# A change to a kernel

A Trainium2 kernel in raw Bass. Each change is traced through the code before it is run; then its result is given, and at the end why.

## The kernel

This version passes the check below. Parts that the changes do not touch are left out, as marked.

~~~python
from contextlib import ExitStack
import concourse.bass as bass
from concourse import mybir
import numpy as np
ALU = mybir.AluOpType
ACT = mybir.ActivationFunctionType
AX = mybir.AxisListType
F32 = mybir.dt.float32
F32R = mybir.dt.float32r
F16 = mybir.dt.float16
BF16 = mybir.dt.bfloat16
B, L, D = 8, 375, 64
NPAIR = B // 2
KSIZE = 32
LOUT = L - KSIZE + 1
NF = L // 2 + 1
S = NF + 1
XCH = 3
XROWS = L // XCH
H = 8
# ... lines 21 to 23 left out
TT = ((0, 128), (128, 128), (256, 88))
NT = len(TT)
# ... lines 26 to 29 left out
NCH = NKEY * NKEY // 128
# ... lines 31 to 47 left out
NWT = _at
BIAS = {n: i for i, n in enumerate(("bq1", "bk1", "bv1", "bo1", "g1", "b1", "fb1a", "fb1b", "fb2", "g2", "b2",
                                    "bq2", "bk2", "bv2", "bo2"))}
NBIAS = len(BIAS)
def audio_tower(nc, consts, xrows, xcols, weights, biases, pkw, wq, wo, tables, out):
    with ExitStack() as ctx:
        def sb(name, shape, dt=F32):
            return ctx.enter_context(nc.sbuf_tensor(name, shape, dt))
        ps = ctx.enter_context(nc.psum_tensor("ps", [128, 8, 512], F32))
        hT = sb("hT", [128, NPAIR, LOUT])
        cst = sb("cst", [128, NCONST])
        wts = sb("wts", [128, NWT])
        bia = sb("bia", [128, NBIAS])
        epst = sb("epst", [128, 1])
        x2T = sb("x2T", [128, NPAIR, LOUT])
        def const(name):
            return cst[:, CONST[name][0]:CONST[name][1]]
        def weight(name):
            return wts[:, WT[name][0]:WT[name][1]]
        def bias(name):
            return bia[:, BIAS[name]:BIAS[name] + 1]
        token_mixer(nc, ps, hT, const, weight, bias, epst, cst, wts, bia, consts, xrows, xcols, weights, biases)
        retention(nc, ps, hT, x2T, epst, const, weight)
        product_key_attention(nc, ps, hT, x2T, const, pkw, wq, wo, tables, out)
def token_mixer(nc, ps, hT, const, weight, bias, epst, cst, wts, bia, consts, xrows, xcols, weights, biases):
    with ExitStack() as ctx:
        def sb(name, shape, dt=F32):
            return ctx.enter_context(nc.sbuf_tensor(name, shape, dt))
        def sem(name):
            return ctx.enter_context(nc.semaphore(name))
        xr = sb("xr", [XROWS, XCH, B * D])
        xT = sb("xT", [128, NPAIR, L])
# ... lines 80 to 90 left out
        P = sb("P", [95, 4, 4, S])
        Z = sb("Z", [95, 4, 4])
# ... lines 93 to 112 left out
        s_const, s_dft, s_sel, s_x, s_xT, s_w = sem("s_const"), sem("s_dft"), sem("s_sel"), sem("s_x"), sem("s_xT"), sem("s_w")
# ... lines 114 to 132 left out
        with nc.Block() as block:
# ... lines 134 to 147 left out
            def _(pool):
# ... lines 149 to 154 left out
                def feed_values(par, p):
                    for kt, (k0, kn) in enumerate(QT):
                        blocks = vz[0:kn, par, kt, :].rearrange("p (h x) -> p h x", h=H)
                        for b2 in range(2):
                            c0 = 64 * b2
# ... lines 160 to 183 left out
            def _(pe):
# ... lines 185 to 219 left out
                def turn_probabilities(k, t):
                    hf, n = t % 2, QT[t // 4][1]
                    pe.wait_ge(pn_ready, k + 1)
                    pe.wait_ge(pt0_ready, k + 1)
                    pe.wait_ge(pt1_ready, k + 1)
                    for j in range(4):
                        for kt, (k0, kn) in enumerate(QT):
                            mm = nc.tensor.transpose(ps[0:kn, 4 + kt, 95 * j:95 * j + n],
                                                     P[0:n, t % 4, j, k0:k0 + kn], const("eye")[0:n, 0:n])
                    mm.then_inc(ptr_done, 1)
                def values(k, par, t):
# ... lines 231 to 234 left out
                    for j in range(4):
                        for kt, (k0, kn) in enumerate(QT):
                            at = 128 * (4 * hf + j) + 64 * b2
# ... lines 238 to 273 left out
                for b2 in range(2):
                    for hf in range(2):
                        for g in range(2):
                            if b2 == 0 and hf == 0:
                                pe.wait_ge(ln_done, g + 1)
                            bank = (4 * b2 + 2 * hf + g + 4) % 8
# ... lines 280 to 318 left out
            def _(act):
# ... lines 320 to 340 left out
                def exponentials(t):
                    hf, n = t % 2, QT[t // 4][1]
                    for j in range(4):
                        a = nc.scalar.activation(P[0:n, t % 4, j, :], ps[0:n, 2 * hf + j // 2, (j % 2) * S:(j % 2 + 1) * S],
                                                 ACT.Exp, bias=ebias[0:n, hf, j:j + 1], scale=DH ** -0.5,
                                                 accum_out=Z[0:n, t % 4, j:j + 1])
# ... lines 347 to 350 left out
                with act.Fori(0, NPAIR) as p:
                    def copy_turned(t):
                        act.wait_ge(ptr_done, 8 * p + t + 1)
                        nc.scalar.activation(PT[:, t % 2, 1, :], ps[0:95, 5, 0:380], ACT.Copy).then_inc(pt1_ready, 1)
# ... lines 355 to 370 left out
                for k in range(8):
                    b2, hf, g = k // 4, (k // 2) % 2, k % 2
                    act.wait_ge(ff1_mm, k + 1)
                    nc.scalar.activation(hff[:, b2, hf, 2 * S * g:2 * S * (g + 1)], ps[:, (k + 4) % 8, 0:2 * S], ACT.Relu,
                                         bias=bias(("fb1a", "fb1b")[hf])).then_inc(relu_done, 1)
# ... lines 376 to 384 left out
                nc.scalar.activation(s2[:, :], ps[:, 7, 0:S], ACT.Exp, bias=m2[:, 1:2], scale=DH ** -0.5,
                                     accum_out=z2[:, 0:1]).then_inc(soft2, 1)
# ... lines 387 to 391 left out
            def _(dve):
# ... lines 393 to 433 left out
                with dve.Fori(0, NPAIR // 2) as pp:
                    for par in range(2):
                        p = pp * 2 + par
                        def copy_turned(t):
                            dve.wait_ge(ptr_done, 8 * p + t + 1)
                            V.tensor_copy(PT[:, t % 2, 0, :], ps[0:95, 4, 0:380]).then_inc(pt0_ready, 1)
# ... lines 440 to 516 left out
def retention(nc, ps, hT, x2T, epst, const, weight):
    with ExitStack() as ctx:
        def sb(name, shape, dt=F32):
            return ctx.enter_context(nc.sbuf_tensor(name, shape, dt))
        def sem(name):
            return ctx.enter_context(nc.semaphore(name))
# ... lines 523 to 538 left out
        with nc.Block() as block:
# ... lines 540 to 625 left out
            def _(dve):
# ... lines 627 to 642 left out
                def decay(b):
                    for t, (t0, n) in enumerate(TT):
# ... lines 645 to 647 left out
                        V.tensor_tensor(dec[0:n, b % 2, t, 0:LOUT - t0], ps[0:n, 3 * (b % 2) + t, 0:LOUT - t0],
                                        const("decay")[0:n, 0:LOUT - t0], ALU.mult).then_inc(dec_ready, 1)
                def add(b):
                    rows = slice(64 * (b % 2), 64 * (b % 2) + 64)
                    dve.wait_ge(ret_mm, b + 1)
                    V.tensor_tensor(hT[rows, b // 2, :], hT[rows, b // 2, :], ps[rows, 6 + b % 2, 0:LOUT], ALU.add).then_inc(ret_done, 1)
# ... lines 654 to 659 left out
def product_key_attention(nc, ps, hT, x2T, const, pkw, wq, wo, tables, out):
    with ExitStack() as ctx:
        def sb(name, shape, dt=F32):
            return ctx.enter_context(nc.sbuf_tensor("k_" + name, shape, dt))
        def sem(name):
            return ctx.enter_context(nc.semaphore("k_" + name))
        NDC = NCH // 2
        WINDOW = (0, 2, 3, 1)
        STEPS = 6 + 6 + 6 + 2 + 1 + 3 + 3 + 3
        SPLIT = (1, 3)
        SPLITS = [d for d in range(NDC) if d % 4 in SPLIT]
        NSPLIT = len(SPLITS)
        NPART = 2 * NSPLIT // 8
        FIRST_ROW = (2, 6)
        RING, SPLIT_RING = 8, 4
        LEAD = 5
        MID0, MID1 = 6, 7
# ... lines 677 to 679 left out
        wqh = sb("wqh", [64, 2, D])
        wos = sb("wos", [64, H, D])
        pkw_sb = sb("pkw_sb", [DKEY, H, 128])
        pkw0 = const("dft")[0:DKEY, 0:128 * H].rearrange("p (h x) -> p h x", h=H)
        wf = sb("wf", [64, H + 1, 2, NKEY])
        sel = sb("sel", [128, 2, 8, 128], F16)
        eye16 = sb("eye16", [128, 128], F16)
# ... lines 687 to 693 stand in the diff
        cand = sb("cand", [128, NT, NCAND])
        rc = sb("rc", [128, NT, NCAND])
        fin = sb("fin", [128, NT, TOPK])
        small = sb("small", [128, 5, NT])
        MX, AM, LOW, DT, EDT = range(5)
        off = sb("off", [128, NT])
        ecs = sb("ecs", [128, NT, NCAND])
        zs = sb("zs", [128, NT])
# ... lines 702 to 712 left out
        P = sb("P", [128, NT, LOUT])
        nmax = sb("nmax", [128, NT])
        zz = sb("zz", [128, NT])
        rz = sb("rz", [128, NT])
        PT = sb("PT", [128, NT, LOUT])
        s_tab, tab_high_ready, tab_low_ready = [sem("s_tab0"), sem("s_tab1")], sem("tab_high_ready"), sem("tab_low_ready")
        high_done, low_done = sem("high_done"), sem("low_done")
# ... lines 720 to 725 stand in the diff
        a_ready, clamped, low_step, high_ready, x_mm, x_ready = (
            sem("a_ready"), sem("clamped"), sem("low_step"), sem("high_ready"), sem("x_mm"), sem("x_ready"))
        log_mm, e_done, w_done, main_done = sem("log_mm"), sem("e_done"), sem("w_done"), sem("main_done")
        gains_mm, gains_ready, kv_ready, vw_mm, vw_ready, q_mm, qT_ready = (
            sem("gains_mm"), sem("gains_ready"), sem("kv_ready"), sem("vw_mm"), sem("vw_ready"), sem("q_mm"), sem("qT_ready"))
        s_mm, nmax_done, p_done, rz_ready, pn_ready, pt_mm, pt_ready, pt1_ready = (
            sem("s_mm"), sem("nmax_done"), sem("p_done"), sem("prz_ready"), sem("pn_ready"), sem("ppt_mm"),
            sem("ppt_ready"), sem("pt1_ready"))
        y_mm, y_done = sem("y_mm"), sem("y_done")
        AHEAD = {q_mm: 1, gain_ready: 1, main_done: 8, y_done: 1}
        def ahead(s):
            return AHEAD[s]
        def wait_alone(eng, s, value):
            eng.wait_ge(s, value)
            eng.sem_inc(passed, 1)
# ... lines 741 to 745 left out
        def part_of(t, slot, pair, half):
            if isinstance(pair, int):
                at = (2 * pair + half) * NPART
# ... lines 749 to 755 left out
        def score_area(t, pj):
            return ((4 + pj, 0), (4 + pj, 128), (MID1, 0))[t]
        def rounds(eng, body):
            with eng.Fori(0, H // 2) as hh:
                for slot in range(2):
                    body.head(hh, slot)
                    with eng.Fori(0, NPAIR) as pair:
                        for par in range(2):
                            g = hh * 8 + pair + 4 * slot
                            i = hh * 16 + pair * 2 + (8 * slot + par)
                            body.item(i, slot, par, g, pair)
        with nc.Block() as block:
            @block.sync
            def _(sync):
                def load(slot, head):
                    if isinstance(head, int):
                        t, q = tables[head], wq[:, head, :]
                    else:
                        t = tables[bass.ds(head, 1)].rearrange("a p c d -> p (a c) d")
                        q = wq[:, bass.ds(head, 1), :].rearrange("p a d -> p (a d)")
                    sync.dma_start(tab[:, slot, :, :], t).then_inc(s_tab[slot], 16)
                    sync.dma_start(wqh[:, slot, :], q).then_inc(s_tab[slot], 16)
                for s, n in AHEAD.items():
                    sync.sem_inc(s, n)
                sync.dma_start(const("dft")[0:DKEY, 0:128 * H], pkw[:, 0:128 * H]).then_inc(s_load, 16)
# ... lines 781 to 803 stand in the diff
                        pe.wait_ge(low_step, n + 1)
                        pe.wait_ge(sim_ready, n + 2)
                    else:
                        pe.wait_ge(x_ready, 2 * n + 1)
                    bank = ps[:, MID0, :].bitcast(F16)
                    for k in range(2):
                        for t, (t0, m) in enumerate(TT):
                            mm = tr_(bank[:, LOUT * k + t0:LOUT * k + t0 + m],
# ... lines 812 to 818 left out
                def table_sum(i, slot, par, d):
                    sums = ps[:, 4 + par, 0:LOUT]
                    if d not in SPLITS:
                        at = 8 * WINDOW[d // 4] + 2 * (d % 4)
                        pe.wait_ge(w_done, i * NDC + (d + 1))
# ... lines 824 to 826 left out
                    else:
                        q = split_at(d)
                        at = 2 * (WINDOW[d // 4] * len(SPLIT) + SPLIT.index(d % 4))
# ... lines 830 to 835 left out
                        for k in range(2):
                            mm = mm_(sums, tab_high[:, slot, at + k, :], W_low[:, q % SPLIT_RING, k, :], start=False,
                                     stop=(d == NDC - 1 and k == 1))
                    mm.then_inc(main_done, 1)
                def spread_gains(i, pj):
                    pe.wait_ge(y_done, i + ahead(y_done))
                    pe.wait_ge(gain_ready, i + ahead(gain_ready))
                    for t, (t0, m) in enumerate(TT):
                        mm = tr_(ps[:, MID1, t0:t0 + m], gain[0:m, pj, t:t + 1].to_broadcast([m, 128]), eye[0:m, 0:m])
# ... lines 845 to 851 stand in the diff
                    for t, (t0, m) in enumerate(TT):
                        mm = mm_(ps[0:m, MID1, 64 * t:64 * t + 64], kv[0:64, t0:t0 + m], rhs, start=True, stop=True)
                    mm.then_inc(vw_mm, 1)
                def attention_scores(i, pj, last=False):
                    if not last:
                        pe.wait_ge(qT_ready, i + 1)
                    wait_alone(pe, vw_ready, i + 1)
                    for t, (t0, m) in enumerate(TT):
                        keys = t0 + m
                        bank, c0 = score_area(t, pj)
                        mm_(ps[0:m, bank, c0:c0 + keys], qT[64:128, pj, t0:t0 + m], kv[64:128, 0:keys], start=True, stop=False)
# ... lines 863 to 869 stand in the diff
                            if t >= kt:
                                mm = tr_(ps[0:kn, bank, c0 + t0 - k0:c0 + t0 - k0 + m], P[0:m, t, k0:k0 + kn], eye[0:m, 0:m])
                    mm.then_inc(pt_mm, 1)
                def attention_output(i):
                    pe.wait_ge(pt_ready, i + 1)
                    pe.wait_ge(pt1_ready, i + 1)
                    for t, (t0, m) in enumerate(TT):
                        for kt, (k0, kn) in enumerate(TT[:t + 1]):
# ... lines 878 to 898 left out
                pe.wait_ge(y_ready0, NT)
# ... lines 900 to 902 left out
                pe.wait_ge(x_ready, 2)
# ... lines 904 to 908 left out
                class Body:
                    @staticmethod
                    def head(hh, slot):
                        wait_alone(pe, s_tab[slot], hh * 32 + 32)
                        wait_alone(pe, tab_low_ready, hh * 16 + (8 * slot + 8))
                    @staticmethod
                    def item(i, slot, par, g, pair):
                        nj = 1 - par
# ... lines 917 to 944 stand in the diff
                spread_gains(n, 1)
                project_values(n, H - 1)
                attention_scores(n, 1, last=True)
                turn_probabilities(n, 1)
                attention_output(n)
            @block.scalar
            def _(act):
                A = nc.scalar.activation
                def copy_similarities(n):
                    act.wait_ge(sim_mm, n + 1)
# ... lines 955 to 957 left out
                    A(sS[0:88, 2, :, :], ps[0:88, MID0, 256:384], ACT.Copy).then_inc(sim_ready, 1)
                def candidate_weights(n):
                    act.wait_ge(rel_ready, n + 1)
                    A(ecs[:, :, :], ecs[:, :, :], ACT.Exp)
                    act.wait_ge(thr_step, n * 4 + 3)
                    A(small[:, EDT, :], small[:, DT, :], ACT.Exp).then_inc(ecs_ready, 1)
                def high_part(n):
                    act.wait_ge(clamped, n * 2 + 2)
                    A(spl[:, :, :, 0, :], aS[:, :, :, :], ACT.Copy).then_inc(high_ready, 1)
                def copy_turned(n, par, r):
                    act.wait_ge(x_mm, n * 2 + (r + 1))
                    A(X[:, par, 2 * r:2 * r + 2, :], ps[:, MID0, :].bitcast(F16)[:, 0:2 * LOUT], ACT.Copy).then_inc(x_ready, 1)
                def exponentials(i, d):
                    act.wait_ge(main_done, i * NDC + (d - RING + 1 + ahead(main_done)))
                    act.wait_ge(log_mm, i * NDC + (d + 1))
                    A(W[:, d % RING, :, :], ps[:, 2 * (d % 2):2 * (d % 2) + 2, 0:LOUT], ACT.Exp).then_inc(e_done, 1)
                def weights_high(i, d):
                    act.wait_ge(main_done, i * NDC + (split_before(d, SPLIT_RING) + 1 + ahead(main_done)))
                    act.wait_ge(w_done, i * NDC + (d + 1))
                    A(W_high[:, split_at(d) % SPLIT_RING, :, :], W[:, d % RING, :, :], ACT.Copy).then_inc(high_done, 1)
                def table_high(slot, loads, pair, half):
                    act.wait_ge(s_tab[slot], loads * 32)
                    o, rows = part_of(tab_high, slot, pair, half), rows_of(slot, pair, half)
                    A(o, rows, ACT.Copy).then_inc(tab_high_ready, 1)
                def copy_gains(i):
                    act.wait_ge(gains_mm, i + 1)
                    A(gains[:, :], ps[:, MID1, 0:LOUT], ACT.Copy).then_inc(gains_ready, 1)
                def copy_projected_values(i):
                    act.wait_ge(vw_mm, i + 1)
                    A(vw[:, 0:2, :], ps[:, MID1, 0:128], ACT.Copy)
                    A(vw[0:88, 2, :], ps[0:88, MID1, 128:192], ACT.Copy).then_inc(vw_ready, 1)
# ... lines 989 to 1001 stand in the diff
                    A(PT[0:88, 2, 0:88], ps[0:88, MID1, LOUT:LOUT + 88], ACT.Copy).then_inc(pt_ready, 1)
                act.wait_ge(wf_mm, 1)
                A(wf[:, 0, :, :], ps[0:64, 0:2, 0:64], ACT.Copy).then_inc(wf_ready, 1)
                act.wait_ge(zeroed, 6)
                copy_similarities(0)
                for p in range(2):
                    act.wait_ge(wf_mm, p + 2)
                    A(wf[:, 1:H, p, :], ps[0:64, 2 + p, 64:512].rearrange("p (h k) -> p h k", h=H - 1), ACT.Copy).then_inc(wf_ready, 1)
                for t, (t0, m) in enumerate(TT):
                    act.wait_ge(y_mm0, t + 1)
                    A(y[0:m, :, t, :], ps[0:m, (0, 1, 4)[t], :].rearrange("p (b d) -> p b d", b=B), ACT.Copy).then_inc(y_ready0, 1)
# ... lines 1013 to 1022 left out
                for d in range(LEAD - 2):
                    if d in SPLITS:
                        weights_high(0, d)
                class Body:
                    @staticmethod
                    def head(hh, slot):
                        pass
                    @staticmethod
# ... lines 1031 to 1071 stand in the diff
                    act.dma_start(out[:, t0:t0 + m, :].rearrange("b t d -> t b d"), y[0:m, :, t, :]).then_inc(s_out, 16)
                act.wait_ge(s_out, 16 * NT)
            @block.gpsimd
            def _(pool):
                G = nc.gpsimd
                def centre(n, a, o):
                    G.tensor_tensor(aS[:, :, a:4:2, :], sS[:, :, a, :].rearrange("p t (u j) -> p t u j", u=2),
                                    o.to_broadcast([128, NT, 2, 32]), ALU.subtract).then_inc(a_ready, 1)
# ... lines 1080 to 1083 left out
                def relative_sums(n):
                    pool.wait_ge(top_step, n * STEPS + 24)
                    G.tensor_tensor(ecs[:, :, :], cand[:, :, :], fin[:, :, 0:1].to_broadcast([128, NT, NCAND]), ALU.subtract).then_inc(rel_ready, 1)
# ... lines 1087 to 1089 left out
                def low_part(n):
                    pool.wait_ge(high_ready, n + 1)
                    G.tensor_tensor(spl[:, :, :, 1, :], aS[:, :, :, :],
                                    spl[:, :, :, 0, :], ALU.subtract).then_inc(low_step, 1)
# ... lines 1094 to 1098 left out
                def table_low(slot, head, pair, half):
                    pool.wait_ge(tab_high_ready, head * 8 + (pair * 2 + (half + 1)))
                    G.tensor_tensor(part_of(tab_low, slot, pair, half), rows_of(slot, pair, half),
                                    part_of(tab_high, slot, pair, half).bitcast(F32), ALU.subtract).then_inc(tab_low_ready, 1)
# ... lines 1103 to 1110 left out
                class Body:
                    @staticmethod
                    def head(hh, slot):
                        pass
                    @staticmethod
                    def item(i, slot, par, g, pair):
                        for d in range(NDC):
                            if d == 1:
# ... lines 1119 to 1143 stand in the diff
                    else:
                        wait_alone(dve, sim_ready, n + 1)
                    for t, (t0, m) in enumerate(TT):
                        for p in range(2):
                            o = top[0:m, t, p, 8:16] if second else top[0:m, t, p, 0:8]
                            V.max(o, (rp if second else sS)[0:m, t, p, :]).then_inc(top_step, 1)
                def halves_drop(n, p):
                    wait_alone(dve, top_step, n * STEPS + 6)
                    for t, (t0, m) in enumerate(TT):
                        V.match_replace(rp[0:m, t, p, :], top[0:m, t, p, 0:8], sS[0:m, t, p, :], NEG).then_inc(top_step, 1)
                def candidates(n):
                    dve.wait_ge(top_step, n * STEPS + 18)
                    for r, c, lo, hi, k in ((0, 0, 0, 4, 16), (1, 64, 4, 16, 3)):
                        V.tensor_tensor(cand[:, :, c:c + (hi - lo) * k].rearrange("p t (a b) -> p t a b", b=k),
                                        top[:, :, 1, lo:hi, None].to_broadcast([128, NT, hi - lo, k]),
                                        top[:, :, 0, None, 0:k].to_broadcast([128, NT, hi - lo, k]), ALU.add).then_inc(top_step, 1)
# ... lines 1160 to 1162 left out
                def sums_max(n, second):
                    wait_alone(dve, top_step, n * STEPS + (27 if second else 21))
                    for t in range(NT):
                        o = fin[:, t, 8:16] if second else fin[:, t, 0:8]
                        V.max(o, (rc if second else cand)[:, t, :]).then_inc(top_step, 1)
# ... lines 1168 to 1171 left out
                def threshold(n):
                    dve.wait_ge(top_step, n * STEPS + STEPS)
                    mx = fin[:, :, 0]
                    V.scalar_tensor_tensor(small[:, LOW, :], small[:, AM, :], -DELTA, fin[:, :, 15], ALU.mult, ALU.add).then_inc(thr_step, 1)
                    dve.wait_ge(thr_step, n * 4 + 1)
                    V.scalar_tensor_tensor(small[:, MX, :], mx, -80.0, small[:, LOW, :], ALU.add, ALU.max).then_inc(thr_step, 1)
                    dve.wait_ge(thr_step, n * 4 + 2)
                    V.tensor_tensor(small[:, DT, :], small[:, MX, :], mx, ALU.subtract).then_inc(thr_step, 1)
                    V.tensor_tensor(off[:, :], small[:, MX, :], top[:, :, 1, 0], ALU.subtract).then_inc(thr_step, 1)
# ... lines 1181 to 1185 left out
                def softmax_sum(n):
                    dve.wait_ge(ecs_ready, n + 1)
                    for t in range(NT):
                        V.scalar_tensor_tensor(ecs[:, t, :], cand[:, t, :], small[:, MX, t:t + 1], ecs[:, t, :], ALU.is_ge, ALU.mult,
                                               accum_out=zs[:, t:t + 1]).then_inc(z_done, 1)
                def token_gain(n, par):
                    dve.wait_ge(z_done, n * 3 + 3)
                    V.reciprocal(zs[:, :], zs[:, :]).then_inc(rz_z, 1)
                    dve.wait_ge(rz_z, n + 1)
                    V.tensor_tensor(gain[:, par, :], small[:, EDT, :], zs[:, :], ALU.mult).then_inc(gain_ready, 1)
                def weights(i, d):
                    dve.wait_ge(e_done, i * NDC + (d + 1))
                    V.scalar_tensor_tensor(W[:, d % RING, :, :], ps[:, 2 * (d % 2):2 * (d % 2) + 2, 0:LOUT], 0.0, W[:, d % RING, :, :],
                                           ALU.is_ge, ALU.mult).then_inc(w_done, 1)
                def scale_sums(i, pj):
                    dve.wait_ge(gains_ready, i + 1)
                    dve.wait_ge(main_done, i * NDC + ahead(main_done))
                    V.tensor_tensor(kv[:, :], ps[:, 4 + pj, 0:LOUT], gains[:, :], ALU.mult).then_inc(kv_ready, 1)
                def row_max(i, pj):
                    dve.wait_ge(s_mm, i + 1)
                    for t, (t0, m) in enumerate(TT):
# ... lines 1207 to 1213 stand in the diff
                    V.tensor_copy(PT[:, 1, 0:216], ps[:, 4 + pj, 0:216]).then_inc(pt1_ready, 1)
                def add_output(i, b):
                    dve.wait_ge(y_mm, i + 1)
                    for t, (t0, m) in enumerate(TT):
                        o = y[0:m, b, t, :] if isinstance(b, int) else y[0:m, bass.ds(b, 1), t, :].rearrange("p a d -> p (a d)")
                        a = V.scalar_tensor_tensor(o, ps[0:m, MID1, 64 * t:64 * t + 64], rz[0:m, t:t + 1], o, ALU.mult, ALU.add)
# ... lines 1220 to 1227 stand in the diff
                V.memset(sS[:, 2, :, :], 0.0).then_inc(zeroed, 1)
                V.memset(top[:, 2, :, :], 0.0).then_inc(zeroed, 1)
                V.memset(gain[:, :, :], 0.0).then_inc(zeroed, 1)
                V.memset(zz[:, :], 1.0).then_inc(zeroed, 1)
                cast(sel[:, :, :, :].rearrange("p w c m -> p (w c m)"), "sel")
                cast(eye16[:, :], "eye")
# ... lines 1234 to 1254 left out
                for pair in range(NPAIR):
                    for half in range(2):
                        V.tensor_tensor(part_of(tab_low, 0, pair, half), rows_of(0, pair, half),
                                        part_of(tab_high, 0, pair, half).bitcast(F32), ALU.subtract).then_inc(tab_low_ready, 1)
                halves(1)
                class Body:
                    @staticmethod
                    def head(hh, slot):
                        pass
                    @staticmethod
                    def item(i, slot, par, g, pair):
                        nj = 1 - par
                        for d in range(NDC):
                            if d + LEAD - 1 < NDC:
                                weights(i, d + LEAD - 1)
                            else:
                                weights(i + 1, d + LEAD - 1 - NDC)
                            if d == 0:
                                sums_max(i + 1, False)
# ... lines 1274 to 1309 stand in the diff
                row_max(n, 1)
                row_sum(n)
                copy_turned_probabilities(n, 1)
                add_output(n, B - 1)
def _constants():
    c = np.zeros((128, NCONST), np.float32)
# ... lines 1316 to 1403 left out
~~~

## The check

Each version is built for the chip and then run in the instruction-level simulator with its race detector on. The run must end, and the outputs must be finite and agree with the reference within bounds. A version can fail by a data race, a semaphore race, a deadlock, NaN or inf, wrong values, a read of memory that it has not written, or a refusal by the build. The simulator fills memory that was never written with NaN and refuses most reads of bytes that still belong to an earlier tile.

## Change 1, to the kernel above

~~~diff
--- before.py
+++ after.py
@@ -687,7 +687,8 @@
         eyeb = sb("eyeb", [128, 128], BF16)
         causb = sb("causb", [128, 128], BF16)
         y = sb("y", [128, B, NT, D])
-        xs = sb("xs", [64, 2, LOUT])
+        xs = sb("xs", [64, LOUT])
+        xq = sb("xq", [64, 2, LOUT])
         sS = sb("sS", [128, NT, 2, NKEY])
         rp = sb("rp", [128, NT, 2, NKEY])
         top = sb("top", [128, NT, 2, TOPK])
@@ -720,6 +721,7 @@
         s_load, s_wo, s_out, passed = sem("s_load"), sem("s_wo"), sem("s_out"), sem("passed")
         cast_done, zeroed, wf_mm, wf_ready, y_mm0, y_ready0 = (
             sem("cast_done"), sem("zeroed"), sem("wf_mm"), sem("wf_ready"), sem("y_mm0"), sem("y_ready0"))
+        tok_ready, xq_ready = sem("tok_ready"), sem("xq_ready")
         xs_ready, sim_mm, sim_ready, top_step, thr_step, rel_ready, ecs_ready, z_done, rz_z, gain_ready = (
             sem("xs_ready"), sem("sim_mm"), sem("sim_ready"), sem("top_step"), sem("thr_step"), sem("rel_ready"), sem("ecs_ready"),
             sem("z_done"), sem("rz_z"), sem("gain_ready"))
@@ -781,23 +783,40 @@
                 sync.dma_start(pkw_sb[:, :, :].rearrange("p a b -> p (a b)"), pkw[:, 128 * H:256 * H]).then_inc(s_load, 16)
                 load(0, 0)
                 sync.dma_start(wos[:, :, :], wo).then_inc(s_wo, 16)
-                load(1, 1)
-                with sync.Fori(0, H // 2 - 1) as hh:
-                    for slot in range(2):
-                        wait_alone(sync, main_done, hh * (16 * NDC) + (8 * NDC * (slot + 1) + ahead(main_done)))
-                        wait_alone(sync, q_mm, hh * 16 + (8 * (slot + 1) + ahead(q_mm)))
-                        load(slot, hh * 2 + (slot + 2))
-                sync.wait_ge(s_tab[0], 32 * (H // 2))
-                sync.sem_inc(s_tab[0], 32)
+                for half in range(2):
+                    sync.dma_start(xq[:, half, :], x2T[64 * half:64 * half + 64, 0, :]).then_inc(xq_ready, 16)
+                for n in range(1, 3):
+                    wait_alone(sync, sim_mm, n)
+                    sync.dma_start(xs[:, :], x2T[64 * (n % 2):64 * (n % 2) + 64, n // 2, :]).then_inc(xs_ready, 16)
+                class Body:
+                    @staticmethod
+                    def head(hh, slot):
+                        wait_alone(sync, main_done, hh * (16 * NDC) + (8 * NDC * slot + ahead(main_done)))
+                        wait_alone(sync, q_mm, hh * 16 + (8 * slot + ahead(q_mm)))
+                        load(1 - slot, (hh * 2 + (slot + 1)) % H)
+                    @staticmethod
+                    def item(i, slot, par, g, pair):
+                        def tokens(half, at):
+                            return x2T[64 * half:64 * half + 64, bass.ds(at % NPAIR, 1), :].rearrange("p a s -> p (a s)")
+                        wait_alone(sync, q_mm, i + (1 + ahead(q_mm)))
+                        sync.dma_start(xq[:, par, :], tokens(par, pair + 1)).then_inc(xq_ready, 16)
+                        wait_alone(sync, sim_mm, i + 3)
+                        sync.dma_start(xs[:, :], tokens(1 - par, pair + (1 + par))).then_inc(xs_ready, 16)
+                rounds(sync, Body)
             @block.tensor
             def _(pe):
                 mm_, tr_ = nc.tensor.matmul, nc.tensor.transpose
                 eye = const("eye")
                 def similarities(n, par, head):
-                    wait_alone(pe, xs_ready, n + 1)
+                    if isinstance(n, int) and n == 0:
+                        pe.wait_ge(tok_ready, 1)
+                    else:
+                        if not isinstance(n, int):
+                            pe.wait_ge(x_ready, n * 2 - 2)
+                        wait_alone(pe, xs_ready, n * 16)
                     for t, (t0, m) in enumerate(TT):
                         rhs = (wf[:, head, :, :] if isinstance(head, int) else wf[:, bass.ds(head, 1), :, :].rearrange("p a b k -> p (a b) k"))
-                        mm = mm_(ps[0:m, MID0, 128 * t:128 * t + 128], xs[:, par, t0:t0 + m], rhs, start=True, stop=True)
+                        mm = mm_(ps[0:m, MID0, 128 * t:128 * t + 128], xs[:, t0:t0 + m], rhs, start=True, stop=True)
                     mm.then_inc(sim_mm, 1)
                 def turn_scores(n, r):
                     if r == 0:
@@ -845,7 +864,8 @@
                     mm.then_inc(gains_mm, 1)
                 def queries(i, slot, par, pj):
                     wait_alone(pe, kv_ready, i + 1)
-                    mm_(ps[64:128, 4 + pj, 0:LOUT], wqh[:, slot, :], xs[:, par, :], start=True, stop=True).then_inc(q_mm, 1)
+                    wait_alone(pe, xq_ready, i * 16 + 32)
+                    mm_(ps[64:128, 4 + pj, 0:LOUT], wqh[:, slot, :], xq[:, par, :], start=True, stop=True).then_inc(q_mm, 1)
                 def project_values(i, head):
                     wait_alone(pe, kv_ready, i + 1)
                     rhs = wos[:, head, :] if isinstance(head, int) else wos[:, bass.ds(head, 1), :].rearrange("p a d -> p (a d)")
@@ -863,7 +883,7 @@
                         mm = mm_(ps[0:m, bank, c0 + t0:c0 + keys], eyeb[0:m, 0:m], causb[0:m, 0:m], start=False, stop=True)
                     mm.then_inc(s_mm, 1)
                 def turn_probabilities(i, pj):
-                    pe.wait_ge(p_done, i + 1)
+                    pe.wait_ge(p_done, i * 3 + 3)
                     for kt, (k0, kn) in enumerate(TT):
                         bank, c0 = ((MID1, 0), (4 + pj, 0), (MID1, LOUT))[kt]
                         for t, (t0, m) in enumerate(TT):
@@ -917,28 +937,30 @@
                         for d in range(NDC):
                             pe.wait_ge(w_done, i * NDC + (d + LEAD - 1))
                             if d + LEAD < NDC:
+                                if d + LEAD == NDC // 2:
+                                    pe.wait_ge(x_ready, i * 2 + 2)
                                 log_weights(i, par, d + LEAD)
                             else:
                                 if d + LEAD == NDC:
-                                    pe.wait_ge(x_ready, i * 2 + 4)
+                                    pe.wait_ge(x_ready, i * 2 + 3)
                                 log_weights(i + 1, nj, d + LEAD - NDC)
                             table_sum(i, slot, par, d)
-                            if d == 0:
+                            if d == 1:
                                 spread_gains(i, nj)
-                            if d == 3:
+                            if d == 5:
                                 queries(i, slot, par, nj)
                                 project_values(i, g // 4 if par else ((g + 31) // 4) % 8)
-                            if d == 5:
-                                attention_scores(i, nj)
                             if d == 6:
                                 similarities(i + 2, par, (g + 1) // 4)
-                            if d == 8:
+                            if d == 7:
+                                attention_scores(i, nj)
+                            if d == 9:
                                 turn_scores(i + 1, 0)
-                            if d == 9:
+                            if d == 12:
+                                turn_probabilities(i, nj)
+                            if d == 13:
                                 turn_scores(i + 1, 1)
-                            if d == 10:
-                                turn_probabilities(i, nj)
-                            if d == 12:
+                            if d == 14:
                                 attention_output(i)
                 rounds(pe, Body)
                 n = H * B
@@ -989,13 +1011,11 @@
                 def copy_queries(i, par, pj):
                     act.wait_ge(q_mm, i + (1 + ahead(q_mm)))
                     A(qT[64:128, par, :], ps[64:128, 4 + pj, 0:LOUT], ACT.Copy, scale=D ** -0.5).then_inc(qT_ready, 1)
-                def probabilities(i, pj):
+                def probabilities(i, pj, t):
                     act.wait_ge(nmax_done, i * 3 + 3)
-                    for t, (t0, m) in enumerate(TT):
-                        bank, c0 = score_area(t, pj)
-                        a = A(P[0:m, t, 0:t0 + m], ps[0:m, bank, c0:c0 + t0 + m], ACT.Exp, bias=nmax[0:m, t:t + 1],
-                              accum_out=zz[0:m, t:t + 1])
-                    a.then_inc(p_done, 1)
+                    m, (bank, c0) = TT[t][1], score_area(t, pj)
+                    A(P[0:m, t, 0:TT[t][0] + m], ps[0:m, bank, c0:c0 + TT[t][0] + m], ACT.Exp, bias=nmax[0:m, t:t + 1],
+                      accum_out=zz[0:m, t:t + 1]).then_inc(p_done, 1)
                 def copy_turned_probabilities(i):
                     act.wait_ge(pt_mm, i + 1)
                     A(PT[:, 0, :], ps[:, MID1, 0:LOUT], ACT.Copy)
@@ -1031,41 +1051,45 @@
                     def item(i, slot, par, g, pair):
                         nj = 1 - par
                         for d in range(NDC):
+                            if d == 6:
+                                high_part(i + 1)
+                            if d == 10:
+                                copy_turned(i + 1, nj, 0)
                             if d + LEAD < NDC:
                                 exponentials(i, d + LEAD)
                             else:
                                 exponentials(i + 1, d + LEAD - NDC)
-                            if d == 6:
-                                high_part(i + 1)
                             if (d + LEAD - 2) % NDC in SPLITS:
                                 if d + LEAD - 2 < NDC:
                                     weights_high(i, d + LEAD - 2)
                                 else:
                                     weights_high(i + 1, d + LEAD - 2 - NDC)
-                            if d == 1:
+                            if d == 2:
                                 copy_gains(i)
                             if d == 4:
+                                candidate_weights(i + 1)
+                            if d == 6:
                                 copy_queries(i, par, nj)
                                 copy_projected_values(i)
-                            if d == 5:
-                                candidate_weights(i + 1)
                             if d == 7:
                                 copy_similarities(i + 2)
-                            if d == 8:
-                                probabilities(i, nj)
-                            if d == 9:
-                                copy_turned(i + 1, nj, 0)
                             if d == 10:
+                                probabilities(i, nj, 0)
+                            if d == 11:
+                                probabilities(i, nj, 1)
+                                probabilities(i, nj, 2)
+                            if d == 13:
+                                copy_turned_probabilities(i)
+                            if d == 14:
                                 copy_turned(i + 1, nj, 1)
-                            if d == 11:
-                                copy_turned_probabilities(i)
-                            if d == 13:
+                            if d == 15:
                                 table_high(1 - slot, i // 16 + (1 + slot), pair, par)
                 rounds(act, Body)
                 n = H * B
                 copy_gains(n)
                 copy_projected_values(n)
-                probabilities(n, 1)
+                for t in range(NT):
+                    probabilities(n, 1, t)
                 copy_turned_probabilities(n)
                 act.wait_ge(y_done, n + 1 + ahead(y_done))
                 for t, (t0, m) in enumerate(TT):
@@ -1119,25 +1143,21 @@
                                 centre_second(i + 1)
                             if d == 2:
                                 relative_sums(i + 1)
-                            if d == 5:
+                            if d == 4:
                                 centre_first(i + 1)
-                            if d == 7:
-                                low_part(i + 1)
                             if (d + LEAD - 2) % NDC in SPLITS:
                                 if d + LEAD - 2 < NDC:
                                     weights_low(i, d + LEAD - 2)
                                 else:
                                     weights_low(i + 1, d + LEAD - 2 - NDC)
-                            if d == 14:
+                            if d == 6:
+                                low_part(i + 1)
+                            if d == 15:
                                 table_low(1 - slot, i // 8 + 1, pair, par)
                 rounds(pool, Body)
             @block.vector
             def _(dve):
                 V = nc.vector
-                def take_tokens(par, pair):
-                    s = x2T[64 * par:64 * par + 64, pair, :] if isinstance(pair, int) else \
-                        x2T[64 * par:64 * par + 64, bass.ds(pair, 1), :].rearrange("p a s -> p (a s)")
-                    V.tensor_copy(xs[:, par, :], s).then_inc(xs_ready, 1)
                 def halves_max(n, second):
                     if second:
                         wait_alone(dve, top_step, n * STEPS + 12)
@@ -1207,7 +1227,7 @@
                         bank, c0 = score_area(t, pj)
                         V.tensor_reduce(nmax[0:m, t:t + 1], ps[0:m, bank, c0:c0 + t0 + m], AX.X, ALU.max, negate=True).then_inc(nmax_done, 1)
                 def row_sum(i):
-                    dve.wait_ge(p_done, i + 1)
+                    dve.wait_ge(p_done, i * 3 + 3)
                     V.reciprocal(rz[:, :], zz[:, :]).then_inc(rz_ready, 1)
                 def copy_turned_probabilities(i, pj):
                     dve.wait_ge(pt_mm, i + 1)
@@ -1220,8 +1240,7 @@
                     a.then_inc(y_done, 1)
                 def cast(o, name):
                     V.tensor_copy(o, const(name)).then_inc(cast_done, 1)
-                take_tokens(0, 0)
-                take_tokens(1, 0)
+                V.tensor_copy(xs[:, :], x2T[0:64, 0, :]).then_inc(tok_ready, 1)
                 V.memset(wf[:, H, :, :], 0.0).then_inc(wf_ready, 1)
                 V.memset(ps[:, 5, :], 0.0).then_inc(zeroed, 1)
                 V.memset(qT[:, 1, :], 0.0).then_inc(zeroed, 1)
@@ -1274,36 +1293,35 @@
                             if d == 1:
                                 sums_drop(i + 1)
                             if d == 2:
+                                sums_max(i + 1, True)
+                            if d == 3:
+                                threshold(i + 1)
+                            if d == 4:
                                 scale_sums(i, nj)
-                            if d == 3:
-                                sums_max(i + 1, True)
-                            if d == 4:
-                                threshold(i + 1)
-                                dve.wait_ge(q_mm, i + 1 + ahead(q_mm))
-                                take_tokens(par, (pair + 1) % 4)
                             if d == 5:
                                 clamp_scores(i + 1)
+                            if d == 6:
+                                softmax_sum(i + 1)
                             if d == 7:
+                                token_gain(i + 1, nj)
+                            if d == 8:
+                                halves_max(i + 2, False)
+                            if d == 9:
                                 row_max(i, nj)
-                            if d == 8:
-                                softmax_sum(i + 1)
-                            if d == 9:
-                                row_sum(i)
-                                token_gain(i + 1, nj)
                             if d == 10:
-                                halves_max(i + 2, False)
+                                halves_drop(i + 2, 0)
                             if d == 11:
-                                halves_drop(i + 2, 0)
+                                halves_drop(i + 2, 1)
+                            if d == 12:
+                                halves_max(i + 2, True)
+                            if d == 13:
                                 copy_turned_probabilities(i, nj)
-                            if d == 12:
-                                halves_drop(i + 2, 1)
-                            if d == 13:
-                                add_output(i, pair * 2 if par else ((pair + 3) % 4) * 2 + 1)
                             if d == 14:
-                                halves_max(i + 2, True)
-                            if d == 15:
                                 candidates(i + 2)
                                 largest_score(i + 2)
+                            if d == 15:
+                                row_sum(i)
+                                add_output(i, pair * 2 if par else ((pair + 3) % 4) * 2 + 1)
                 rounds(dve, Body)
                 n = H * B
                 scale_sums(n, 1)
~~~

### Trace

1. Hunks in diff order:
- `xs` becomes `[64, LOUT]`; a new `xq [64, 2, LOUT]` adds 1376 B per partition net.
- New semaphores are `tok_ready` and `xq_ready`.
- Sync: token loads and table loads move into a `rounds` body.
- PE `similarities`: new waits and single-buffer `xs`.
- PE `queries`: reads `xq` and waits `i * 16 + 32`.
- `turn_probabilities` and `row_sum` wait `i * 3 + 3`.
- PE, ACT, Pool and DVE item schedules move; `x_ready` waits are split; `probabilities` is split by t.
- DVE: `take_tokens` goes, and one copy to `xs` increments `tok_ready`.
- DVE: `row_sum` moves from d == 9 to d == 15, beside `add_output`.

2. Space: the growth is 1376 B, and the total cannot be formed because widths are left out.

3. `xs` loads. n = 1 waits `sim_mm` 1, n = 2 waits 2, and item i waits `i + 3`. Each increment is 16, and `similarities(n)` waits 16n. Could two loads share the count? Load n waits for similarity n-1, which waited for load n-1 in full, so one is in flight. The source for i = 0 is n = 3: half 1, pair 1, correct. For i = 7 it is n = 10: half 0, (3 + 2) % 4 = 1, correct.

4. `xq` loads. The two initial loads make 32, and `queries(0)` waits 32. Item 0 waits `q_mm` 2 (head start 1, one matmul) and refills half 0; `queries(1)` waits 48. A middle trip, i = 7, refills half 1 with pair 0 and `queries(9)` reads it after 176. The last trip, `queries(63)`, waits 1040, which is met by item 62. The final `xq` and `xs` loads have no printed reader or wait. They overwrite nothing still read, since `q_mm` and `sim_mm` gate them.

5. Tables. Head (0, 0) waits `main_done` 8 and `q_mm` 1, both met by the head starts, and loads head 1 into slot 1. Head (hh, 1) loads slot 0 after `main_done` hh·256 + 136, when all slot 0 items are summed. `s_tab[0]` reaches 32(hh + 2), and `table_high(0, hh + 2)` asks exactly that. At hh = 3 the count is 160, supplied by reloading head 0. The removed `sync.sem_inc(s_tab[0], 32)` is thereby replaced.

6. Bank 6. Does `similarities(i + 2)` overwrite turned scores still being copied? It waits `x_ready` 2i + 2, the count after `copy_turned(i, ., 1)`. For i = 0 that is 2. `turn_scores(i + 1, 0)` waits `sim_ready` i + 3, so the similarity copy is out first. The part-1 turn waits the part-0 copy with `2 * n + 1`.

7. `X` halves. `log_weights(i + 1, 0)` at d = 11 needs 2i + 3, which is part 0; `log_weights(i, 8)` at d = 3 needs 2i + 2. Which half each d reads stands in left-out lines, so nothing is concluded from it.

8. Bank 7 and banks 4/5. `spread_gains(i)` waits `y_done`; `kv_ready` follows `gains_ready` before `project_values`; `attention_scores` waits `vw_ready`. The scores are read by ACT at d = 10 and 11, and `p_done` 3i + 3 precedes the turn at d = 12. `attention_output` waits both `pt_ready` and `pt1_ready`, so the next `table_sum` finds its bank free.

9. Progress. ACT step 6 needs clamp (DVE 5); DVE 8 needs ACT 7; ACT 7 needs PE 6; DVE 9 needs PE 7; ACT 10 needs PE 9 and DVE 9; PE 12 needs ACT 11; DVE 13 needs PE 12; PE 14 needs ACT 13 and DVE 13; DVE 15 needs PE 14. Each points backwards, and no cycle appears.

10. DVE counts. `top_step` for n = i + 1 reaches 24, 27 and 30 at d = 0, 1 and 2, and `threshold` waits 30 at d = 3. For n = i + 2 the counting resumes at d = 8. `token_gain(i + 1, nj)` writes `gain[nj]` at d = 7, after `scale_sums` waited `gains_ready`, hence after PE read that column.

11. What orders `rz`? `row_sum` ends with `V.reciprocal(rz[:, :], zz[:, :]).then_inc(rz_ready, 1)`. `add_output` has one wait, `dve.wait_ge(y_mm, i + 1)`, and then reads `rz[0:m, t:t + 1]` as a per-partition scalar. It has no wait on `rz_ready`.

Before the change, the reciprocal (d = 9) preceded DVE's `copy_turned_probabilities` (d = 11). That copy increments `pt1_ready`; PE waits `pt1_ready` before the matmuls that lead to `y_mm`, and DVE waits `y_mm`. The reciprocal was covered through that chain, and the epilogue keeps this order.

12. Now at item 0: d = 13 copies and raises `pt1_ready` to 1; PE d = 14 can finish and give `y_mm` 1 at once. DVE d = 15 issues `weights(1, 3)`, the reciprocal, the `y_mm` wait, then the first `scalar_tensor_tensor`. `y_mm` 1 depends only on the d = 13 copy, so it can be met before the reciprocal writes `rz`. Between the two there is no engine instruction, only a wait already satisfiable.

Does DVE queue order close it? The Trainium skill's VectorE page says the drain does not make a same-engine read-after-write safe, and names a `[P,1]` statistic used as the next instruction's scalar operand being read stale without a semaphore. The kernel guards the same pattern elsewhere with `dve.wait_ge(rz_z, n + 1)` after the other reciprocal. Both definitions and the d == 15 branch are printed whole, so no hidden wait sits between them.

13. The reverse direction: `add_output(i)` reading `rz` before `row_sum(i + 1)` writes it is covered, since `y_done` leads to PE's `spread_gains(i + 1)` and back through `gains_ready`. Only the write-then-read is open.

14. Ranking: the unordered `rz` write and read occurs in every item from i = 0 and on every schedule, and no printed line closes it. The unawaited last DMAs are a lesser doubt and come much later. The forecast is that the race detector will report a data race on `rz` between the reciprocal and the first `add_output` instruction.

Verdict before the run: it fails with a data race (chance of passing: 4 in 100).

### Result

The version failed with a data race.

~~~text
RaceCondition: Single-core race (core 0)
READ(k_rz) without proper synchronization with prior op WRITE(k_rz) which is DVE instruction #432, but this READ is only synchronized with DVE instructions through #426.
Prior Instruction I-4944 : DVE Reciprocal wait:S[k_p_done]>=R[DVE_tmp_4941] out=[dt.float32@k_rz_set:[[3, 128], [1, 3]]] in=[dt.float32@k_zz_set:[[3, 128], [1, 3]]]  update:S[k_prz_ready]++1
Current Instruction I-4960 : DVE TensorScalarPtr out=[dt.float32@k_y_set:R[DVE_tmp_4958][[1536, 128], [1, 64]]] in=[dt.float32@ps_set+3584:[[4096, 128], [1, 64]], dt.float32@k_rz_set:[[3, 128], [1, 1]], dt.float32@k_y_set:R[DVE_tmp_4958][[1536, 128], [1, 64]]] op0=AluOpType.mult reverse0=False op1=AluOpType.add reverse1=False apply_transpose=False is_tensor_scalar_addr=False is_scalar_tensor_tensor=True is_tensor_tensor_scan=False negate_second_output=False 
~~~

## Trying a fix

Steps 11 and 12 found this fault. The prior write of k_rz is the reciprocal in row_sum, DVE instruction #432; the current read, TensorScalarPtr, is add_output's first scalar_tensor_tensor. Its y_mm chain orders it only through #426. The repair must wait for that reciprocal's rz_ready.

~~~diff
--- before.py
+++ after.py
@@ -1234,4 +1234,5 @@
                     V.tensor_copy(PT[:, 1, 0:216], ps[:, 4 + pj, 0:216]).then_inc(pt1_ready, 1)
                 def add_output(i, b):
+                    dve.wait_ge(rz_ready, i + 1)
                     dve.wait_ge(y_mm, i + 1)
                     for t, (t0, m) in enumerate(TT):
~~~

Each row_sum raises rz_ready once, so the count is i + 1 before add_output(i), including 65 in the epilogue, and every tile's read is ordered. The next increment comes after this wait in DVE order, and the reciprocal stands ahead of it, so neither a semaphore race nor a deadlock is expected. No space is added. The remaining risk is a hidden second fault among the moved schedules, left-out lines or unawaited last DMAs; passing is likely. Chance of passing: 83 in 100.

The patched version failed with a semaphore race.

~~~text
SemaphoreRace: The program ends on core 0 but no engine of the core is ordered after these semaphore increments. Wait for each on core 0 before the program ends (a plain Pool drain also waits for Pool's own DMAs):
  semaphore $200 k_xq_ready: SP (I-1999) (incremented it to 1056)
  semaphore $201 k_xs_ready: SP (I-2014) (incremented it to 1056)
~~~

### A second try, on top of the first

The first fault is gone: the rz message no longer appears, and this end-of-program fault, which it hid, now shows. SP's last DMAs raise k_xq_ready and k_xs_ready to 1056 each, and no engine is ordered after them. The code agrees: two initial loads on each semaphore give 32, and H * B = 64 items add 16 each. The last query, queries(63), waits xq_ready for 1040, and similarities(65) waits xs_ready for 1040, so the last load of each is unawaited. The change introduced both streams, and step 4 saw these loads but called them harmless. The repair can wait for 1056 on both semaphores. After rounds(sync, Body) every increment has been issued. The final table loads need no further wait: table_high waits s_tab[0] for 160 and s_tab[1] for 128, their last counts.

~~~diff
--- before.py
+++ after.py
@@ -804,4 +804,6 @@
                         sync.dma_start(xs[:, :], tokens(1 - par, pair + (1 + par))).then_inc(xs_ready, 16)
                 rounds(sync, Body)
+                sync.wait_ge(xq_ready, 16 * (H * B + 2))
+                sync.wait_ge(xs_ready, 16 * (H * B + 2))
             @block.tensor
             def _(pe):
~~~

Both waits evaluate to 16 * 66 = 1056, exactly the counts in the message, so the sync engine ends only after the last token loads land. Nothing increments either semaphore afterwards, and each last DMA has already passed its own gate, so neither a race nor a deadlock follows. No space is added. The message lists only these two semaphores. What remains is wrong values, if that comparison comes later in the check. Chance of passing: 92 in 100.

The patched version passed the check.

The last run confirms that both faults are closed in the simulator; the patched version was not run on a chip. The patch cures them: `add_output` waits for its own reciprocal, and sync waits for the last token loads. It gives up no part of the change, but adds a wait before each `add_output`. The first try's "must wait" is too strict: the printed code shows another repair, calling `row_sum(i)` before the copy at d == 13.

## Why change 1 failed

The Trainium skill's VectorE page decides the first fault: the DRAIN does not make a same-engine read-after-write safe, and a `[P,1]` scalar operand was measured stale. Before the change, `row_sum` at d == 9 was covered by the copy's `pt1_ready` at d == 11. A chip could be harmed by an old `rz` whenever `y_mm` is already met; not run.

The second run's message gives the other rule: some engine must be ordered after every DMA's semaphore increment before the program ends.

The trace in hindsight. The forecast was right. Steps 11 and 12 decided it, and the first message confirms step 14's "first `add_output` instruction". One false step: 12 says "`y_mm` 1 depends only on the d = 13 copy". `attention_output` also has `pe.wait_ge(pt_ready, i + 1)`, which ACT raises; the copy is only the latest DVE work behind it, so the finding stands. The counts 1040, 136 and 160 recompute. Step 7 stopped at left-out lines. The lesser doubt in steps 4 and 14, the unawaited final loads, proved to be a real second fault: the check refused it once the `rz` race was gone. Step 4's reason, that the loads overwrite nothing still read, does not order their last increments.

To carry over. When a DVE producer moves within a schedule, find the semaphore chain that covered its consumer's read, and check that the producer still comes before the DVE instruction whose increment starts that chain, or that the consumer waits for the producer's own increment. When a loop prefetches past its last consumer, check that some engine waits for the final loads.
